# Early cross-attention stage in the phase sequence, and the engine split of the sine-argument work in the last FFN and of the value-block copy in masked attention

A Trainium2 kernel in raw Bass, reviewed for correctness before it was run.

## The reference

~~~python
import numpy as np
import jax
import jax.numpy as jnp
def _softmax(x, axis=-1):
    return jax.nn.softmax(x, axis=axis)
def _gelu(x):
    return jax.nn.gelu(x, approximate=True)
def _silu(x):
    return jax.nn.silu(x)
def _sigmoid(x):
    return jax.nn.sigmoid(x)
def _layernorm(x, axis=-1, eps=1e-05):
    m = jnp.mean(x, axis=axis, keepdims=True)
    v = jnp.var(x, axis=axis, keepdims=True)
    return (x - m) / jnp.sqrt(v + eps)
def _scatter_add(tgt, idx, src, axis=0):
    return tgt.at[idx].add(src)
def _segment_sum(src, seg, n):
    return jax.ops.segment_sum(src, seg, n)
kernel_name = 'mk_xattn_ffn_d2_seqx_r4_8facd6'
def setup_inputs(seed: int=0):
    np.random.seed(seed)
    _w = jnp.asarray
    def _rec_inputs():
        import jax
        import jax.numpy as jnp
        _rk = jax.random.key(seed)
        x = 0.002226 + 0.9996 * jax.random.normal(jax.random.fold_in(_rk, 1), (2, 1024, 256), jnp.float32)
        _lenS = 1024 - jax.random.randint(jax.random.fold_in(_rk, 7), (2,), 0, max(1, 1024 // 4) + 1, jnp.int32)
        _lenS2 = 64 - jax.random.randint(jax.random.fold_in(_rk, 8), (2,), 0, max(1, 64 // 4) + 1, jnp.int32)
        _ctx_1024P = jax.random.normal(jax.random.fold_in(_rk, 11), (2, 16, 256), jnp.float32)
        _ctx_1024c = jax.random.dirichlet(jax.random.fold_in(_rk, 511), 0.3 * jnp.ones((16,), jnp.float32), (2, 64))
        _ctx_1024t = jnp.einsum('bsk,bkd->bsd', _ctx_1024c, _ctx_1024P)
        _ctx_1024t = _ctx_1024t * jax.lax.rsqrt(jnp.mean(jnp.square(_ctx_1024t)) + 1e-12) * 0.953939
        ctx_1024 = -0.000125008 + 0.999885 * (_ctx_1024t + 0.3 * jax.random.normal(jax.random.fold_in(_rk, 611), (2, 64, 256), jnp.float32))
        _validS = jnp.arange(1024)[None, :] < _lenS[:, None]
        _validS2 = jnp.arange(64)[None, :] < _lenS2[:, None]
        _causal = jnp.tril(jnp.ones((1024, 1024), dtype=bool))
        mask_BxSxS2_bk0 = jnp.logical_not(jnp.broadcast_to(_validS2[:, None, :], (2, 1024, 64)))
        return (x, ctx_1024, mask_BxSxS2_bk0)
    x, ctx_1024, mask_BxSxS2_bk0 = _rec_inputs()
    def _L0_xattn_setup():
        import jax, jax.numpy as jnp
        import numpy as np
        DIM = 256
        HEADS = 16
        DIM_HEAD = 64
        INNER = HEADS * DIM_HEAD
        EPS = 1e-05
        def _layernorm(x, w, b):
            m = jnp.mean(x, axis=-1, keepdims=True)
            v = jnp.mean(jnp.square(x - m), axis=-1, keepdims=True)
            return (x - m) * jax.lax.rsqrt(v + EPS) * w + b
        key = jax.random.key(seed)
        ks = jax.random.split(key, 9)
        B, N, L = (8, 1024, 64)
        x = jax.random.normal(ks[0], (B, N, DIM), dtype=jnp.float32)
        latents = jax.random.normal(ks[1], (B, L, DIM), dtype=jnp.float32)
        s = 1.0 / np.sqrt(DIM)
        Wq = jax.random.normal(ks[2], (DIM, INNER), dtype=jnp.float32) * s
        Wkv = jax.random.normal(ks[3], (DIM, 2 * INNER), dtype=jnp.float32) * s
        Wo = jax.random.normal(ks[4], (INNER, DIM), dtype=jnp.float32) * (1.0 / np.sqrt(INNER))
        ln1_w = jnp.ones((DIM,), jnp.float32)
        ln1_b = jnp.zeros((DIM,), jnp.float32)
        ln2_w = jnp.ones((DIM,), jnp.float32)
        ln2_b = jnp.zeros((DIM,), jnp.float32)
        return {'x': x, 'latents': latents, 'Wq': Wq, 'Wkv': Wkv, 'Wo': Wo, 'ln1_w': ln1_w, 'ln1_b': ln1_b, 'ln2_w': ln2_w, 'ln2_b': ln2_b}
    _L0_xattn_all = _L0_xattn_setup()
    _L0_xattn_in = {k: v for k, v in _L0_xattn_all.items() if k in ('Wq', 'Wkv', 'Wo', 'ln1_w', 'ln1_b', 'ln2_w', 'ln2_b')}
    del _L0_xattn_all
    def _L0_ffn_setup():
        import jax, jax.numpy as jnp
        import numpy as np
        B, L, D, H, E, TOP_K = (4, 512, 256, 1024, 8, 2)
        LN_EPS = 1e-05
        key = jax.random.key(seed)
        ks = jax.random.split(key, 8)
        x = jax.random.normal(ks[0], (B, L, D), dtype=jnp.float32)
        gate_w = jax.random.normal(ks[1], (D, E), dtype=jnp.float32) / np.sqrt(D)
        w1 = jax.random.normal(ks[2], (E, D, H), dtype=jnp.float32) / np.sqrt(D)
        b1 = jnp.zeros((E, H), dtype=jnp.float32)
        w2 = jax.random.normal(ks[3], (E, H, D), dtype=jnp.float32) / np.sqrt(H)
        b2 = jnp.zeros((E, D), dtype=jnp.float32)
        gamma = jnp.ones((D,), dtype=jnp.float32)
        beta = jnp.zeros((D,), dtype=jnp.float32)
        return {'x': x, 'gate_w': gate_w, 'w1': w1, 'b1': b1, 'w2': w2, 'b2': b2, 'gamma': gamma, 'beta': beta}
    _L0_ffn_all = _L0_ffn_setup()
    _L0_ffn_in = {k: v for k, v in _L0_ffn_all.items() if k in ('gate_w', 'w1', 'b1', 'w2', 'b2', 'gamma', 'beta')}
    del _L0_ffn_all
    def _L1_xattn_setup():
        import jax, jax.numpy as jnp
        import numpy as np
        NUM_HEADS = 16
        def softmax1(attn):
            padded = jnp.pad(attn, ((0, 0), (0, 0), (0, 0), (0, 1)))
            return jax.nn.softmax(padded, axis=-1)[..., :-1]
        key = jax.random.key(seed)
        ks = jax.random.split(key, 7)
        B, N, M, C = (2, 256, 1024, 256)
        x = jax.random.normal(ks[0], (B, N, C), dtype=jnp.float32)
        context = jax.random.normal(ks[1], (B, M, C), dtype=jnp.float32)
        mask = jax.random.randint(ks[2], (B, N, M), 0, 2) > 0
        s = 1.0 / np.sqrt(C)
        Wq = jax.random.normal(ks[3], (C, C), dtype=jnp.float32) * s
        Wkv = jax.random.normal(ks[4], (C, 2 * C), dtype=jnp.float32) * s
        Wproj = jax.random.normal(ks[5], (C, C), dtype=jnp.float32) * s
        bproj = jnp.zeros((C,), dtype=jnp.float32)
        return {'x': x, 'context': context, 'mask': mask, 'Wq': Wq, 'Wkv': Wkv, 'Wproj': Wproj, 'bproj': bproj}
    _L1_xattn_all = _L1_xattn_setup()
    _L1_xattn_in = {k: v for k, v in _L1_xattn_all.items() if k in ('Wq', 'Wkv', 'Wproj', 'bproj')}
    del _L1_xattn_all
    def _L1_ffn_setup():
        import jax, jax.numpy as jnp
        import numpy as np
        B, S, D_MODEL, D_FF = (4, 512, 256, 1024)
        def _quantum_transform(hidden, theta, w_real, w_imag):
            imag = w_imag * jnp.sin(theta + hidden * 0.1)
            quantum_phase = jnp.cos(theta) * w_real + jnp.sin(theta) * w_imag
            return hidden + quantum_phase * imag * 0.1
        key = jax.random.key(seed)
        ks = jax.random.split(key, 8)
        return {'x': jax.random.normal(ks[0], (B, S, D_MODEL), dtype=jnp.float32), 'W1': jax.random.normal(ks[1], (D_MODEL, D_FF), dtype=jnp.float32) * (1.0 / np.sqrt(D_MODEL)), 'b1': jnp.zeros((D_FF,), dtype=jnp.float32), 'quantum_phases': jax.random.normal(ks[2], (D_FF,), dtype=jnp.float32) * (2.0 * np.pi), 'quantum_weights_real': jax.random.normal(ks[3], (D_FF,), dtype=jnp.float32) * 0.1, 'quantum_weights_imag': jax.random.normal(ks[4], (D_FF,), dtype=jnp.float32) * 0.1, 'W2': jax.random.normal(ks[5], (D_FF, D_MODEL), dtype=jnp.float32) * (1.0 / np.sqrt(D_FF)), 'b2': jnp.zeros((D_MODEL,), dtype=jnp.float32)}
    _L1_ffn_all = _L1_ffn_setup()
    _L1_ffn_in = {k: v for k, v in _L1_ffn_all.items() if k in ('W1', 'b1', 'quantum_phases', 'quantum_weights_real', 'quantum_weights_imag', 'W2', 'b2')}
    del _L1_ffn_all
    return {'x': x, 'ctx_1024': ctx_1024, 'mask_BxSxS2_bk0': mask_BxSxS2_bk0, 'L0_xattn_Wq': _L0_xattn_in['Wq'], 'L0_xattn_Wkv': _L0_xattn_in['Wkv'], 'L0_xattn_Wo': _L0_xattn_in['Wo'], 'L0_xattn_ln1_w': _L0_xattn_in['ln1_w'], 'L0_xattn_ln1_b': _L0_xattn_in['ln1_b'], 'L0_xattn_ln2_w': _L0_xattn_in['ln2_w'], 'L0_xattn_ln2_b': _L0_xattn_in['ln2_b'], 'L0_ffn_gate_w': _L0_ffn_in['gate_w'], 'L0_ffn_w1': _L0_ffn_in['w1'], 'L0_ffn_b1': _L0_ffn_in['b1'], 'L0_ffn_w2': _L0_ffn_in['w2'], 'L0_ffn_b2': _L0_ffn_in['b2'], 'L0_ffn_gamma': _L0_ffn_in['gamma'], 'L0_ffn_beta': _L0_ffn_in['beta'], 'L1_xattn_Wq': _L1_xattn_in['Wq'], 'L1_xattn_Wkv': _L1_xattn_in['Wkv'], 'L1_xattn_Wproj': _L1_xattn_in['Wproj'], 'L1_xattn_bproj': _L1_xattn_in['bproj'], 'L1_ffn_W1': _L1_ffn_in['W1'], 'L1_ffn_b1': _L1_ffn_in['b1'], 'L1_ffn_quantum_phases': _L1_ffn_in['quantum_phases'], 'L1_ffn_quantum_weights_real': _L1_ffn_in['quantum_weights_real'], 'L1_ffn_quantum_weights_imag': _L1_ffn_in['quantum_weights_imag'], 'L1_ffn_W2': _L1_ffn_in['W2'], 'L1_ffn_b2': _L1_ffn_in['b2']}
def reference(x, ctx_1024, mask_BxSxS2_bk0, L0_xattn_Wq, L0_xattn_Wkv, L0_xattn_Wo, L0_xattn_ln1_w, L0_xattn_ln1_b, L0_xattn_ln2_w, L0_xattn_ln2_b, L0_ffn_gate_w, L0_ffn_w1, L0_ffn_b1, L0_ffn_w2, L0_ffn_b2, L0_ffn_gamma, L0_ffn_beta, L1_xattn_Wq, L1_xattn_Wkv, L1_xattn_Wproj, L1_xattn_bproj, L1_ffn_W1, L1_ffn_b1, L1_ffn_quantum_phases, L1_ffn_quantum_weights_real, L1_ffn_quantum_weights_imag, L1_ffn_W2, L1_ffn_b2):
    import jax
    import jax.numpy as jnp
    def _L0_xattn_ref(x, latents, Wq, Wkv, Wo, ln1_w, ln1_b, ln2_w, ln2_b):
        import jax, jax.numpy as jnp
        import numpy as np
        DIM = 256
        HEADS = 16
        DIM_HEAD = 64
        INNER = HEADS * DIM_HEAD
        EPS = 1e-05
        def _layernorm(x, w, b):
            m = jnp.mean(x, axis=-1, keepdims=True)
            v = jnp.mean(jnp.square(x - m), axis=-1, keepdims=True)
            return (x - m) * jax.lax.rsqrt(v + EPS) * w + b
        B, L, _ = latents.shape
        xn = _layernorm(x, ln1_w, ln1_b)
        ln = _layernorm(latents, ln2_w, ln2_b)
        q = ln @ Wq
        kv_input = jnp.concatenate([xn, ln], axis=-2)
        kv = kv_input @ Wkv
        k, v = jnp.split(kv, 2, axis=-1)
        def heads(t):
            b, s, _ = t.shape
            return t.reshape(b, s, HEADS, DIM_HEAD).transpose(0, 2, 1, 3)
        q, k, v = (heads(q), heads(k), heads(v))
        scale = 1.0 / np.sqrt(np.sqrt(DIM_HEAD))
        logits = jnp.einsum('bhld,bhsd->bhls', q * scale, k * scale)
        w = jax.nn.softmax(logits.astype(jnp.float32), axis=-1).astype(logits.dtype)
        out = jnp.einsum('bhls,bhsd->bhld', w, v)
        out = out.transpose(0, 2, 1, 3).reshape(B, L, INNER)
        return out @ Wo
    def _L0_ffn_ref(x, gate_w, w1, b1, w2, b2, gamma, beta):
        import jax, jax.numpy as jnp
        import numpy as np
        B, L, D, H, E, TOP_K = (4, 512, 256, 1024, 8, 2)
        LN_EPS = 1e-05
        residual = x
        mu = jnp.mean(x, axis=-1, keepdims=True)
        var = jnp.mean(jnp.square(x - mu), axis=-1, keepdims=True)
        xn = (x - mu) * jax.lax.rsqrt(var + LN_EPS) * gamma + beta
        probs = jax.nn.softmax(jnp.einsum('bld,de->ble', xn, gate_w), axis=-1)
        w, idx = jax.lax.top_k(probs, TOP_K)
        w = w / jnp.sum(w, axis=-1, keepdims=True)
        cw = jnp.sum(w[..., None] * jax.nn.one_hot(idx, E, dtype=x.dtype), axis=2)
        h = jax.nn.gelu(jnp.einsum('bld,edh->eblh', xn, w1) + b1[:, None, None, :], approximate=False)
        out_e = jnp.einsum('eblh,ehd->ebld', h, w2) + b2[:, None, None, :]
        output = jnp.einsum('ble,ebld->bld', cw, out_e)
        return output + residual
    def _L1_xattn_ref(x, context, mask, Wq, Wkv, Wproj, bproj):
        import jax, jax.numpy as jnp
        import numpy as np
        NUM_HEADS = 16
        def softmax1(attn):
            padded = jnp.pad(attn, ((0, 0), (0, 0), (0, 0), (0, 1)))
            return jax.nn.softmax(padded, axis=-1)[..., :-1]
        B, N, C = x.shape
        M = context.shape[1]
        H = NUM_HEADS
        d = C // H
        scale = d ** (-0.5)
        q = (x @ Wq).reshape(B, N, H, d).transpose(0, 2, 1, 3)
        kv = (context @ Wkv).reshape(B, M, 2, H, d)
        k = kv[:, :, 0].transpose(0, 2, 1, 3)
        v = kv[:, :, 1].transpose(0, 2, 1, 3)
        attn = jnp.einsum('bhnd,bhmd->bhnm', q, k) * scale
        neg = -jnp.finfo(attn.dtype).max
        attn = jnp.where(mask[:, None, :, :], neg, attn)
        attn = softmax1(attn)
        out = jnp.einsum('bhnm,bhmd->bhnd', attn, v)
        out = out.transpose(0, 2, 1, 3).reshape(B, N, C)
        return out @ Wproj + bproj
    def _L1_ffn_ref(x, W1, b1, quantum_phases, quantum_weights_real, quantum_weights_imag, W2, b2):
        import jax, jax.numpy as jnp
        import numpy as np
        B, S, D_MODEL, D_FF = (4, 512, 256, 1024)
        def _quantum_transform(hidden, theta, w_real, w_imag):
            imag = w_imag * jnp.sin(theta + hidden * 0.1)
            quantum_phase = jnp.cos(theta) * w_real + jnp.sin(theta) * w_imag
            return hidden + quantum_phase * imag * 0.1
        hidden = jnp.einsum('bsd,df->bsf', x, W1) + b1
        q = _quantum_transform(hidden, quantum_phases, quantum_weights_real, quantum_weights_imag)
        act = jax.nn.relu(q)
        return jnp.einsum('bsf,fd->bsd', act, W2) + b2
    x = x + _L0_xattn_ref(ctx_1024, _layernorm(x, axis=-1), L0_xattn_Wq, L0_xattn_Wkv, L0_xattn_Wo, L0_xattn_ln1_w, L0_xattn_ln1_b, L0_xattn_ln2_w, L0_xattn_ln2_b)
    x = x + _L0_ffn_ref(_layernorm(x, axis=-1), L0_ffn_gate_w, L0_ffn_w1, L0_ffn_b1, L0_ffn_w2, L0_ffn_b2, L0_ffn_gamma, L0_ffn_beta)
    x = x + _L1_xattn_ref(_layernorm(x, axis=-1), ctx_1024, mask_BxSxS2_bk0, L1_xattn_Wq, L1_xattn_Wkv, L1_xattn_Wproj, L1_xattn_bproj)
    x = x + _L1_ffn_ref(_layernorm(x, axis=-1), L1_ffn_W1, L1_ffn_b1, L1_ffn_quantum_phases, L1_ffn_quantum_weights_real, L1_ffn_quantum_weights_imag, L1_ffn_W2, L1_ffn_b2)
    return x
_drawn_inputs = setup_inputs
def setup_inputs(seed=0):
    import zlib
    import numpy as np
    out = dict(_drawn_inputs(seed))
    spreads = {'L0_xattn_ln1_w': (1.0, 0.6),
     'L0_xattn_ln1_b': (0.0, 0.38),
     'L0_xattn_ln2_w': (1.0, 0.2),
     'L0_xattn_ln2_b': (0.0, 0.1),
     'L0_ffn_b1': (0.0, 0.325),
     'L0_ffn_b2': (0.0, 0.1),
     'L0_ffn_gamma': (1.0, 0.2),
     'L0_ffn_beta': (0.0, 0.1),
     'L1_xattn_bproj': (0.0, 0.1),
     'L1_ffn_b1': (0.0, 0.1),
     'L1_ffn_b2': (0.0, 0.1)}
    factors = {'L1_ffn_quantum_phases': 29.837,
     'L1_ffn_quantum_weights_real': 64.0,
     'L1_ffn_quantum_weights_imag': 24.127}
    for name, (base, spread) in spreads.items():
        noise = np.random.default_rng([zlib.crc32(name.encode()), seed]).standard_normal(out[name].shape)
        drawn = base * np.exp(spread * noise) if base else spread * noise
        out[name] = jnp.asarray(drawn.astype(out[name].dtype))
    for name, factor in factors.items():
        out[name] = (out[name] * factor).astype(out[name].dtype)
    return out
~~~

## The kernel before

This version gave wrong values:

~~~text
output 0 (2, 1024, 256): relative error 1.899e-01 (under 2e-2 is asked for); farthest at (1, 269, 142): 1.1503649950027466 for 4.176735877990723
~~~

Parts that the change does not touch are left out, as marked.

~~~python
from contextlib import ExitStack
import numpy as np
import concourse.bass as bass
from concourse import mybir
P = 128
BATCH, TOK, D = 2, 1024, 256
CTX = 64
TILES = BATCH * TOK // P
TPB = TOK // P
DC = D // P
EPS = 1e-5
HEADS0, DH0 = 16, 64
INNER = HEADS0 * DH0
PAIRS = HEADS0 // 2
KEYS = TOK + CTX
KCH = TPB + 1
QUADS = 4
FF = 1024
E = 8
SLOT_TILES = 2 * (TILES + E // 2)
ROUND = 12582912.0
LEAD = 8
STEPS = 4 * QUADS
ALU = mybir.AluOpType
ACT = mybir.ActivationFunctionType
AX = mybir.AxisListType
# ... lines 27 to 31 left out
class Sems:
    def __init__(self, nc, ctx):
        self.nc, self.ctx = nc, ctx
    def __call__(self, name):
        return self.ctx.enter_context(self.nc.semaphore(name))
def layer_norm_transposed(nc, tag, x, h, ps, ident, affine, out_t, nested, add_residual, keep_rows=False):
    with ExitStack() as ctx:
        sb = lambda n, s, dt=F32: ctx.enter_context(nc.sbuf_tensor(f"{tag}_{n}", s, dt))
        sem = lambda n: ctx.enter_context(nc.semaphore(f"{tag}_{n}"))
# ... lines 41 to 124 left out
VECTORS = [("L0_xattn_ln1_w", D), ("L0_xattn_ln1_b", D), ("L0_xattn_ln2_w", D), ("L0_xattn_ln2_b", D),
           ("L0_ffn_gamma", D), ("L0_ffn_beta", D), ("L1_ffn_b1", FF), ("L1_ffn_quantum_phases", FF),
           ("L1_ffn_quantum_weights_real", FF), ("L1_ffn_quantum_weights_imag", FF)]
VROWS = sum(n // P for _, n in VECTORS)
# ... lines 129 to 134 left out
def load_and_prepare(nc, a, x_sb, ctx_sb, ctx_t, ctx_ln_t, ident, ps, vecs):
    with ExitStack() as ctx:
        sb = lambda n, s, dt=F32: ctx.enter_context(nc.sbuf_tensor(f"prep_{n}", s, dt))
        sem = lambda n: ctx.enter_context(nc.semaphore(f"prep_{n}"))
# ... lines 139 to 146 left out
        def _(sp):
            sp.dma_start(ctx_sb[:], a["ctx_1024"].rearrange("b s d -> (b s) d")).then_inc(ctx_loaded, 16)
            sp.dma_start(x_sb[:], a["x"].rearrange("b (t p) d -> p (b t) d", p=P)).then_inc(x_loaded, 16)
            for name, (r0, r1) in vector_columns().items():
                sp.dma_start(vrows[r0:r1, :], a[name].rearrange("(c p) -> c p", p=P)).then_inc(vec_loaded, 16)
            sp.wait_ge(x_loaded, 16)
        @block.gpsimd
        def _(pool):
            nc.gpsimd.memset(ident[:], 0.0).then_inc(id_zero, 1)
            nc.gpsimd.memset(neghalf[:], -0.5).then_inc(id_zero, 1)
            pool.wait_ge(id_zero, 2)
# ... lines 158 to 172 left out
        def _(pe):
            pe.wait_ge(id_ready, 1)
            pe.wait_ge(ctx_loaded, 16)
            for c in range(DC):
                nc.tensor.transpose(ps[:, 0, c * P:(c + 1) * P], ctx_sb[:, c * P:(c + 1) * P], ident[:]).then_inc(turned, 1)
            pe.wait_ge(vec_loaded, 16 * len(VECTORS))
            nc.tensor.transpose(ps[:, 2, 0:VROWS], vrows[:, :], ident[0:VROWS, 0:VROWS]).then_inc(turned, 1)
            pe.wait_ge(step, 4)
            for c in range(DC):
                nc.tensor.transpose(ps[:, 1, c * P:(c + 1) * P], cn[:, c * P:(c + 1) * P], ident[:]).then_inc(turned, 1)
        @block.scalar
        def _(act):
# ... lines 185 to 196 left out
def perceiver_attention(nc, a, x_sb, ln_t, ctx_ln_t, ident, ps):
    psf = ps[:, :, :].rearrange("p b n -> p (b n)")
    with ExitStack() as ctx:
        sb = lambda n, s, dt=F32: ctx.enter_context(nc.sbuf_tensor(f"at_{n}", s, dt))
        sem = lambda n: ctx.enter_context(nc.semaphore(f"at_{n}"))
# ... lines 202 to 221 left out
        TB, OB = 6, 7
# ... lines 223 to 229 left out
        def _(pool):
# ... lines 231 to 233 left out
            with pool.Fori(0, BATCH) as b:
                pool.wait_ge(v_proj, b * (3 * PAIRS))
                nc.gpsimd.tensor_copy(lnb[:, :, 0:TOK], ln_t[:, :, ds(b * TOK, TOK)]).then_inc(batch_copied, 1)
                nc.gpsimd.tensor_copy(lnb[:, :, TOK:KEYS], ctx_ln_t[:, :, ds(b * CTX, CTX)]).then_inc(batch_copied, 1)
                with pool.Fori(0, PAIRS) as p:
                    it = b * PAIRS + p
# ... lines 240 to 244 left out
        def _(pe):
# ... lines 246 to 267 left out
            pe.wait_ge(ones_set, 2)
            with pe.Fori(0, BATCH) as b:
                with pe.Fori(0, PAIRS) as p:
                    it = b * PAIRS + p
                    pe.wait_ge(batch_copied, b * 2 + 2)
                    pe.wait_ge(x_added, b * TPB)
                    pe.wait_ge(w_staged, it * 3 + 3)
                    pe.wait_ge(exp_done, it * STEPS)
# ... lines 276 to 327 left out
                for i in range(TPB):
                    if i >= 4:
                        pe.wait_ge(x_added, b * TPB + i - 3)
                    for pr in range(PAIRS):
                        mm = nc.tensor.matmul(ps[:, i % 4, 0:D], ot[:, pr, i * P:(i + 1) * P], wo[:, pr, :],
# ... lines 333 to 335 left out
        def _(act):
            with act.Fori(0, BATCH) as b:
                with act.Fori(0, PAIRS) as p:
                    it = b * PAIRS + p
                    act.wait_ge(q_proj, it + 1)
# ... lines 341 to 359 left out
        def _(dve):
# ... lines 361 to 373 left out
            dve.wait_ge(ones_set, 2)
            with dve.Fori(0, BATCH) as b:
                with dve.Fori(0, PAIRS) as p:
                    it = b * PAIRS + p
                    dve.wait_ge(pv_done, it * QUADS)
# ... lines 379 to 405 left out
                for i in range(TPB):
                    dve.wait_ge(wo_done, b * TPB + i + 1)
                    nc.vector.tensor_tensor(x_sb[:, b * TPB + i, :], ps[:, i % 4, 0:D], x_sb[:, b * TPB + i, :],
                                            ALU.add).then_inc(x_added, 1)
            dve.wait_ge(x_added, BATCH * TPB)
def route(nc, a, outer, xn_t, h, ps):
    slots = nc.dram_tensor("slot_rows", [SLOT_TILES * P, D], F32, kind="Internal").ap()
    results = nc.dram_tensor("slot_results", [SLOT_TILES * P, D], F32, kind="Internal").ap()
    keep = lambda n, s, dt=F32: outer.enter_context(nc.sbuf_tensor(f"moe_{n}", s, dt, side="right"))
# ... lines 415 to 418 left out
    with ExitStack() as c1:
        zero = c1.enter_context(nc.sbuf_tensor("moe_zero", [P, D], F32))
        zeroed, zset, scattered = (c1.enter_context(nc.semaphore(f"moe_{n}")) for n in ("zeroed", "zset", "scattered"))
# ... lines 422 to 438 left out
    return slots, results, slot, share, tile_expert
def run_experts(nc, a, x_sb, ident, ps, gamma, beta, tables):
    slots, results, slot, share, tile_expert = tables
    expert_tiles(nc, a, ident, ps, gamma, beta, slots, results, tile_expert)
    combine(nc, x_sb, slot, share, results)
def gather_route(nc, a, xn_t, ps, slot, share, tile_expert):
    with ExitStack() as ctx:
        sb = lambda n, s, dt=F32: ctx.enter_context(nc.sbuf_tensor(f"rt_{n}", s, dt))
        sem = lambda n: ctx.enter_context(nc.semaphore(f"rt_{n}"))
        gw = sb("gw", [P, DC, E])
        TE = [P, TILES, E]
# ... lines 450 to 493 left out
        def _(dve):
# ... lines 495 to 501 left out
            V = nc.vector
# ... lines 503 to 536 left out
            step(V.tensor_scalar(padded[:], inclusive[:, TILES - 1, :], 1.0 / P, 127.0 / P - 0.5 + 0.5 / P, ALU.mult, ALU.add))
            step(V.tensor_scalar(padded[:], padded[:], ROUND, None, ALU.add))
            step(V.tensor_scalar(padded[:], padded[:], ROUND, float(P), ALU.subtract, ALU.mult))
            step(V.tensor_copy(escan[0][:], padded[:]))
            es, s = 0, 1
# ... lines 542 to 554 left out
            SE = [P, SLOT_TILES, E]
# ... lines 556 to 559 left out
def expert_tiles(nc, a, ident, ps, gamma, beta, slots, results, tile_expert):
    with ExitStack() as ctx:
        sb = lambda n, s, dt=F32: ctx.enter_context(nc.sbuf_tensor(f"ex_{n}", s, dt))
        sem = lambda n: ctx.enter_context(nc.semaphore(f"ex_{n}"))
        FC = FF // P
# ... lines 565 to 569 left out
        xt = sb("xt", [P, 2, DC, P])
        hid = sb("hid", [P, 2, FF])
        hid_t = sb("hid_t", [P, 2, FC, P])
        y = sb("y", [P, 2, D])
# ... lines 574 to 578 left out
        XB, HB, TB, YB = 0, 1, 5, 7
        NT = SLOT_TILES
        block = ctx.enter_context(nc.Block())
        @block.sync
        def _(sp):
            for s in rows_loaded + b1_loaded + b2_loaded + stored:
                sp.sem_inc(s, LEAD)
            w1_src = a["L0_ffn_w1"].rearrange("e (c p) h -> p e c h", p=P)
            w2_src = a["L0_ffn_w2"].rearrange("e (f p) d -> p e f d", p=P)
# ... lines 588 to 602 left out
            for j in range(2):
                load(j, j, False)
            with sp.Fori(1, NT // 2) as u:
                for j in range(2):
                    load(u * 2 + j, j, True)
# ... lines 608 to 613 left out
        def _(pe):
            for s in (x_turned, h_done, g_turned, y_done):
                pe.sem_inc(s, LEAD)
            def turn_rows(s, u, j):
                pe.wait_ge(rows_loaded[j], (u + 1) * 16 + LEAD)
                pe.wait_ge(x_evac, s * DC + LEAD)
                for c in range(DC):
                    mm = nc.tensor.transpose(ps[:, XB, c * P:(c + 1) * P], rows[:, j, c * P:(c + 1) * P], ident[:])
                mm.then_inc(x_turned, 1)
            def first_layer(s, j):
# ... lines 624 to 632 left out
            def turn_hidden(s, j):
# ... lines 634 to 636 left out
                for f in range(FC):
                    mm = nc.tensor.transpose(ps[:, TB + f // 4, (f % 4) * P:(f % 4) * P + P],
                                             hid[:, j, f * P:(f + 1) * P], ident[:])
                    if f % 4 == 3:
                        mm.then_inc(g_turned, 1)
# ... lines 642 to 659 left out
            first_layer(0, 0)
            with pe.Fori(0, NT // 2 - 1) as u:
                step(u * 2, 0, (u * 2 + 1, u, 1))
                step(u * 2 + 1, 1, (u * 2 + 2, u + 1, 0))
# ... lines 664 to 666 left out
        def _(act):
            for s in (x_evac, h_act, g_evac_act):
                act.sem_inc(s, LEAD)
            def rows_out(s, j):
                act.wait_ge(x_turned, s + 1 + LEAD)
# ... lines 672 to 675 left out
            def gelu(s, j):
                act.wait_ge(h_biased, s + 1 + LEAD)
                nc.scalar.activation(hid[:, j, :], hid[:, j, :], ACT.Gelu).then_inc(h_act, 1)
            def hidden_out(s, j):
                act.wait_ge(g_turned, s * 2 + 1 + LEAD)
# ... lines 681 to 690 left out
            gelu(0, 0)
            with act.Fori(0, NT // 2 - 1) as u:
                step(u * 2, 0, (u * 2 + 1, 1))
                step(u * 2 + 1, 1, (u * 2 + 2, 0))
# ... lines 695 to 697 left out
        def _(dve):
            for s in (h_biased, g_evac_dve, y_biased):
                dve.sem_inc(s, LEAD)
            def add_b1(s, u, j):
                dve.wait_ge(h_done, s + 1 + LEAD)
                dve.wait_ge(b1_loaded[j], (u + 1) * 16 + LEAD)
                dve.wait_ge(g_turned, s * 2 - 2 + LEAD)
                nc.vector.tensor_tensor(hid[:, j, :].rearrange("p (b n) -> p b n", b=2), ps[:, HB + 2 * j:HB + 2 * j + 2, :],
                                        b1r[:, j, :].rearrange("p (b n) -> p b n", b=2), ALU.add).then_inc(h_biased, 1)
            def hidden_out(s, j):
# ... lines 708 to 721 left out
            add_b1(0, 0, 0)
            with dve.Fori(0, NT // 2 - 1) as u:
                step(u * 2, u, 0, (u * 2 + 1, u, 1))
                step(u * 2 + 1, u, 1, (u * 2 + 2, u + 1, 0))
            step(NT - 2, NT // 2 - 1, 0, (NT - 1, NT // 2 - 1, 1))
            step(NT - 1, NT // 2 - 1, 1, None)
def combine(nc, x_sb, slot, share, results):
    with ExitStack() as ctx:
        NBUF = 4
        got = ctx.enter_context(nc.sbuf_tensor("cb_got", [P, NBUF, D], F32))
        gathered = [ctx.enter_context(nc.semaphore(f"cb_gathered{i}")) for i in range(NBUF)]
        added = ctx.enter_context(nc.semaphore("cb_added"))
# ... lines 734 to 743 left out
        def _(dve):
            for n in range(2 * TILES):
                t = n // 2
                dve.wait_ge(gathered[n % NBUF], 16 * (n // NBUF + 1))
                if n % 2:
                    dve.wait_ge(added, n)
                nc.vector.scalar_tensor_tensor(x_sb[:, t, :], got[:, n % NBUF, :], share[n % 2][:, t:t + 1],
                                               x_sb[:, t, :], ALU.mult, ALU.add).then_inc(added, 1)
            dve.wait_ge(added, 2 * TILES)
def masked_attention(nc, a, x_sb, h_t, ctx_t, ident, ps):
    HEADS, DH, HALF = 16, 16, 8
    with ExitStack() as ctx:
        sb = lambda n, s, dt=F32: ctx.enter_context(nc.sbuf_tensor(f"ma_{n}", s, dt))
        sem = lambda n: ctx.enter_context(nc.semaphore(f"ma_{n}"))
# ... lines 758 to 764 left out
        kt = sb("kt", [P, 2, P])
        v_diag = sb("v_diag", [P, BATCH, HEADS // 2, P])
        vb = sb("vb", [P, HEADS // 2, P])
        qt = sb("qt", [P, 2, 512])
        score = sb("score", [P, 2, HEADS, CTX])
# ... lines 770 to 773 left out
        w_loaded, m_loaded, const, dupd, kv_done, k_out, v_out, prep = (sem(n) for n in (
            "w_loaded", "m_loaded", "const", "dupd", "kv_done", "k_out", "v_out", "prep"))
        vb_ready, q_done, q_evac, s_done, capped, shifted, exped, rec, summed, normed, t_done = (sem(n) for n in (
            "vb_ready", "q_done", "q_evac", "s_done", "capped", "shifted", "exped", "rec", "summed", "normed", "t_done"))
        t_act, t_dve, o_done, o_evac, p_done, x_added, etop_done = (sem(n) for n in (
            "t_act", "t_dve", "o_done", "o_evac", "p_done", "x_added", "etop_done"))
        FMAX = float(np.finfo(np.float32).max)
        block = ctx.enter_context(nc.Block())
        @block.sync
        def _(sp):
            sp.dma_start(wkv[:], a["L1_xattn_Wkv"].rearrange("(c p) n -> p c n", p=P)).then_inc(w_loaded, 16)
            sp.dma_start(wq[:], a["L1_xattn_Wq"].rearrange("(c p) n -> p c n", p=P)).then_inc(w_loaded, 16)
            sp.dma_start(wp[:], a["L1_xattn_Wproj"].rearrange("(c p) n -> p c n", p=P)).then_inc(w_loaded, 16)
            sp.dma_start(mask[:], a["mask_BxSxS2_bk0"].rearrange("b (t p) k -> p (b t) k", p=P)).then_inc(m_loaded, 16)
            sp.dma_start(bproj[:], a["L1_xattn_bproj"].partition_broadcast(P)).then_inc(m_loaded, 16)
        @block.gpsimd
        def _(pool):
            pool.sem_inc(normed, LEAD)
            pool.sem_inc(vb_ready, LEAD)
            nc.gpsimd.memset(hmask[:], 1.0).then_inc(const, 1)
            nc.gpsimd.memset(v_diag[:, :, :, :], 0.0).then_inc(const, 1)
            pool.wait_ge(const, 2)
            nc.gpsimd.affine_select(out=hmask[:], in_=hmask[:], compare_op=ALU.is_ge, fill=0.0, base=0,
                                    pattern=[[-DH, HALF]], channel_multiplier=1).then_inc(const, 1)
            pool.wait_ge(const, 3)
            nc.gpsimd.affine_select(out=hmask[:], in_=hmask[:], compare_op=ALU.is_ge, fill=0.0, base=DH - 1,
                                    pattern=[[DH, HALF]], channel_multiplier=-1).then_inc(const, 1)
            pool.wait_ge(v_out, BATCH * HEADS)
            with pool.Fori(0, BATCH) as b:
                pool.wait_ge(o_done, b * 2 + LEAD)
                nc.gpsimd.tensor_scalar(vb[:, :, :], v_diag[:, b, :, :], 1.0, 1.0, ALU.mult, ALU.mult).then_inc(vb_ready, 1)
                with pool.Fori(0, 2) as g2:
                    for j in range(4):
                        n = (b * 2 + g2) * 4 + j
                        pool.wait_ge(summed, n + 1 + LEAD)
                        nc.gpsimd.tensor_tensor(score[:, j % 2], score[:, j % 2],
                                                den[:, j % 2, :].unsqueeze(2).to_broadcast([P, HEADS, CTX]),
                                                ALU.mult).then_inc(normed, 1)
        @block.tensor
        def _(pe):
            for s in (q_done, s_done, t_done, o_done, p_done):
                pe.sem_inc(s, LEAD)
            pe.wait_ge(w_loaded, 48)
            for m in range(2):
                for c in range(DC):
                    mm = nc.tensor.matmul(ps[:, 0, m * P:(m + 1) * P], wkv[:, c, m * P:(m + 1) * P], ctx_t[:, c, :],
                                          start=(c == 0), stop=(c == DC - 1))
            mm.then_inc(kv_done, 1)
            pe.wait_ge(dupd, DC)
            for b in range(BATCH):
                for c in range(DC):
                    mm = nc.tensor.matmul(ps[:, 1 + b, 0:D], ctx2[:, c, b, :, :].rearrange("p r k -> p (r k)"),
                                          wkv[:, c, D:2 * D], start=(c == 0), stop=(c == DC - 1))
            mm.then_inc(kv_done, 1)
            pe.wait_ge(k_out, 5)
            pe.wait_ge(v_out, BATCH * HEADS)
            with pe.Fori(0, BATCH) as b:
                with pe.Fori(0, 2) as g2:
                    g = b * 2 + g2
                    def scores(j):
# ... lines 834 to 840 left out
                    pe.wait_ge(o_evac, g * 2 + LEAD)
                    pe.wait_ge(vb_ready, b + 1 + LEAD)
                    for m in range(2):
                        for c in range(DC):
                            mm = nc.tensor.matmul(ps[:, m, :], wq[:, c, m * P:(m + 1) * P], h_t[:, c, ds(g * 512, 512)],
                                                  start=(c == 0), stop=(c == DC - 1))
                    mm.then_inc(q_done, 1)
                    pe.wait_ge(q_evac, g + 1 + LEAD)
                    scores(0)
                    scores(1)
                    for j in range(4):
# ... lines 852 to 854 left out
                        pe.wait_ge(t_dve, n + LEAD)
                        pe.wait_ge(x_added, g * 4 + LEAD)
                        for k in range(HEADS // 2):
                            mm = nc.tensor.transpose(ps[:, 6 + k // 4, (k % 4) * P:(k % 4) * P + P],
                                                     score[:, j % 2, 2 * k:2 * k + 2, :].rearrange("p h k -> p (h k)"), ident[:])
                        mm.then_inc(t_done, 1)
                        if j + 2 < 4:
# ... lines 862 to 864 left out
                    for k in range(HEADS // 2):
                        mm = nc.tensor.matmul(ps[:, k // 4, :], vb[:, k, :], pt[:, k, :], start=(k % 4 == 0), stop=(k % 4 == 3))
                    mm.then_inc(o_done, 1)
                    pe.wait_ge(o_evac, g * 2 + 2 + LEAD)
                    for j in range(4):
                        if j >= 2:
                            pe.wait_ge(x_added, g * 4 + j - 1 + LEAD)
                        for c in range(DC):
                            mm = nc.tensor.matmul(ps[:, 6 + j % 2, 0:D], ot[:, c, j * P:(j + 1) * P], wp[:, c, :],
# ... lines 874 to 876 left out
        def _(act):
            for s in (q_evac, exped, etop_done, t_act, o_evac):
                act.sem_inc(s, LEAD)
            for c in range(DC):
                nc.scalar.activation(ctx2[:, c], ctx_t[:, c, :].rearrange("p (b k) -> p b k", b=BATCH).unsqueeze(2)
                                     .to_broadcast([P, BATCH, 2, CTX]), ACT.Copy).then_inc(dupd, 1)
            act.wait_ge(kv_done, 1)
            nc.scalar.activation(kt[:, :, :], ps[:, 0, 0:2 * P].rearrange("p (m k) -> p m k", m=2), ACT.Copy).then_inc(k_out, 1)
            with act.Fori(0, BATCH) as b:
                with act.Fori(0, 2) as g2:
                    g = b * 2 + g2
                    act.wait_ge(q_done, g + 1 + LEAD)
                    act.wait_ge(s_done, g * 4 + LEAD)
                    nc.scalar.activation(qt[:, :, :], ps[:, 0:2, :], ACT.Copy).then_inc(q_evac, 1)
# ... lines 891 to 904 left out
        def _(dve):
            for s in (capped, shifted, summed, t_dve, x_added):
                dve.sem_inc(s, LEAD)
            V = nc.vector
            dve.wait_ge(m_loaded, 32)
            V.tensor_scalar(cap[:, :, :], mask[:, :, :].bitcast(U8), -2.0, 1.0, ALU.mult, ALU.add).then_inc(prep, 1)
            V.tensor_tensor(x_sb[:, :, :], x_sb[:, :, :], bproj[:, :].unsqueeze(1).to_broadcast([P, TILES, D]),
                            ALU.add).then_inc(prep, 1)
            dve.wait_ge(prep, 2)
# ... lines 914 to 924 left out
            for b in range(BATCH):
                for h in range(HEADS):
                    r = slice(CTX * (h % 2), CTX * (h % 2) + CTX)
                    col = (h % HALF) * DH
                    V.tensor_copy(v_diag[r, b, h // 2, col:col + DH], ps[r, 1 + b, h * DH:(h + 1) * DH]).then_inc(v_out, 1)
            with dve.Fori(0, BATCH) as b:
                with dve.Fori(0, 2) as g2:
                    g = b * 2 + g2
                    def shift(j):
# ... lines 934 to 962 left out
                    for j in range(4):
                        dve.wait_ge(p_done, g * 4 + j + 1 + LEAD)
                        row = x_sb[:, ds(g * 4 + j, 1), :]
                        V.tensor_tensor(row, ps[:, 6 + j % 2, 0:D].unsqueeze(1), row, ALU.add).then_inc(x_added, 1)
            dve.wait_ge(x_added, TILES + LEAD)
def phase_ffn(nc, a, x_sb, h_t, vecs, ps):
    FC, SLOTS, G = FF // P, 4, TILES // 4
    INV2PI = float(np.float32(1 / (2 * np.pi)))
    TWO_PI_HI = 6.28125
    TWO_PI_LO = 2 * np.pi - TWO_PI_HI
    PI_IN = float(np.nextafter(np.float32(np.pi), np.float32(0)))
    b1, theta, wr, wi = (vecs[n] for n in ("L1_ffn_b1", "L1_ffn_quantum_phases", "L1_ffn_quantum_weights_real",
                                           "L1_ffn_quantum_weights_imag"))
    with ExitStack() as ctx:
        sb = lambda n, s, dt=F32: ctx.enter_context(nc.sbuf_tensor(f"ff_{n}", s, dt))
        sem = lambda n: ctx.enter_context(nc.semaphore(f"ff_{n}"))
        w1, w2, b2 = sb("w1", [P, DC, FF]), sb("w2", [P, FC, D]), sb("b2", [P, D])
        red, cosv, sinv, coef = (sb(n, [P, FC]) for n in ("red", "cosv", "sinv", "coef"))
        hid, arg, turns, mixed = (sb(n, [P, SLOTS, 512]) for n in ("hid", "arg", "turns", "mixed"))
        w_loaded, small, s_act = sem("w_loaded"), sem("small"), sem("s_act")
        h_done, h_out, arg_done, k_rough, k_done, r_step, r_done, sin_done, q_done, relu_done, y_done, x_added = (
            sem(n) for n in ("h_done", "h_out", "arg_done", "k_rough", "k_done", "r_step", "r_done", "sin_done",
                             "q_done", "relu_done", "y_done", "x_added"))
        block = ctx.enter_context(nc.Block())
        @block.sync
# ... lines 988 to 992 left out
        def _(pe):
            for s in (h_done, y_done):
                pe.sem_inc(s, LEAD)
            pe.wait_ge(w_loaded, 48)
            with pe.Fori(0, G) as g:
                for n in range(FC + 4):
                    if n < FC:
                        pe.wait_ge(h_out, g * FC + (n - 3) + LEAD)
                        for c in range(DC):
                            mm = nc.tensor.matmul(ps[:, n % 4, :], w1[:, c, n * P:(n + 1) * P], h_t[:, c, ds(g * 512, 512)],
                                                  start=(c == 0), stop=(c == DC - 1))
                        mm.then_inc(h_done, 1)
                    if n >= 4:
                        f = n - 4
                        pe.wait_ge(relu_done, g * FC + f + 1 + LEAD)
                        if f == 0:
                            pe.wait_ge(x_added, g * 4 + LEAD)
                        for j in range(4):
                            mm = nc.tensor.matmul(ps[:, 4 + j, 0:D], mixed[:, f % SLOTS, j * P:(j + 1) * P], w2[:, f, :],
                                                  start=(f == 0), stop=(f == FC - 1))
                        mm.then_inc(y_done, 1)
        @block.scalar
        def _(act):
            for s in (h_out, k_done, sin_done, relu_done):
                act.sem_inc(s, LEAD)
            act.wait_ge(small, 6)
            nc.scalar.activation(sinv[:], red[:], ACT.Sin).then_inc(s_act, 1)
            nc.scalar.activation(cosv[:], cosv[:], ACT.Sin).then_inc(s_act, 1)
            with act.Fori(0, G) as g:
                for n in range(FC + 3):
                    if n < FC:
                        act.wait_ge(h_done, g * FC + n + 1 + LEAD)
                        act.wait_ge(q_done, g * FC + n - 3 + LEAD)
                        nc.scalar.activation(hid[:, n % SLOTS, :], ps[:, n % 4, :], ACT.Identity,
                                             bias=b1[:, n:n + 1]).then_inc(h_out, 1)
                    if 1 <= n <= FC:
                        f = n - 1
                        act.wait_ge(k_rough, g * FC + f + 1 + LEAD)
                        nc.scalar.activation(turns[:, f % SLOTS, :], turns[:, f % SLOTS, :], ACT.Copy,
                                             bias=-ROUND).then_inc(k_done, 1)
                    if 2 <= n <= FC + 1:
                        f = n - 2
                        act.wait_ge(r_done, g * FC + f + 1 + LEAD)
                        nc.scalar.activation(arg[:, f % SLOTS, :], arg[:, f % SLOTS, :], ACT.Sin).then_inc(sin_done, 1)
                    if n >= 3:
                        f = n - 3
                        act.wait_ge(q_done, g * FC + f + 1 + LEAD)
                        nc.scalar.activation(mixed[:, f % SLOTS, :], mixed[:, f % SLOTS, :], ACT.Relu).then_inc(relu_done, 1)
        @block.gpsimd
        def _(pool):
            for s in (arg_done, k_rough):
                pool.sem_inc(s, LEAD)
            with pool.Fori(0, G) as g:
                for n in range(FC):
                    s = n % SLOTS
                    pool.wait_ge(h_out, g * FC + n + 1 + LEAD)
                    pool.wait_ge(q_done, g * FC + n - 3 + LEAD)
                    nc.gpsimd.tensor_scalar(arg[:, s, :], hid[:, s, :], 0.1, theta[:, n:n + 1], ALU.mult, ALU.add).then_inc(arg_done, 1)
                    pool.wait_ge(arg_done, g * FC + n + 1 + LEAD)
                    nc.gpsimd.tensor_scalar(turns[:, s, :], arg[:, s, :], INV2PI, ROUND, ALU.mult, ALU.add).then_inc(k_rough, 1)
        @block.vector
        def _(dve):
            for s in (r_step, r_done, q_done, x_added):
                dve.sem_inc(s, LEAD)
            V = nc.vector
            n_small = [0]
            def step(ins):
                n_small[0] += 1
                ins.then_inc(small, 1)
                dve.wait_ge(small, n_small[0])
            step(V.tensor_scalar(red[:], theta, INV2PI, ROUND, ALU.mult, ALU.add))
            step(V.tensor_scalar(red[:], red[:], ROUND, None, ALU.subtract))
            step(V.scalar_tensor_tensor(coef[:], red[:], -TWO_PI_HI, theta, ALU.mult, ALU.add))
            step(V.scalar_tensor_tensor(red[:], red[:], -TWO_PI_LO, coef[:], ALU.mult, ALU.add))
            step(V.tensor_scalar(red[:], red[:], -PI_IN, PI_IN, ALU.max, ALU.min))
            V.tensor_scalar(coef[:], red[:], -1.0, None, ALU.mult).then_inc(s_act, 1)
            dve.wait_ge(s_act, 1)
            V.tensor_tensor(cosv[:], coef[:], red[:], ALU.min).then_inc(s_act, 1)
            dve.wait_ge(s_act, 2)
            step(V.tensor_scalar(cosv[:], cosv[:], float(np.pi / 2), None, ALU.add))
            dve.wait_ge(s_act, 4)
            step(V.tensor_tensor(cosv[:], cosv[:], wr, ALU.mult))
            step(V.tensor_tensor(sinv[:], sinv[:], wi, ALU.mult))
            step(V.tensor_tensor(coef[:], cosv[:], sinv[:], ALU.add))
            step(V.scalar_tensor_tensor(coef[:], coef[:], 0.1, wi, ALU.mult, ALU.mult))
            dve.wait_ge(w_loaded, 48)
            step(V.tensor_tensor(x_sb[:, :, :], x_sb[:, :, :], b2[:, :].unsqueeze(1).to_broadcast([P, TILES, D]), ALU.add))
            with dve.Fori(0, G) as g:
                for n in range(1, FC + 3):
                    if n <= FC:
                        f = n - 1
                        s = f % SLOTS
                        dve.wait_ge(k_done, g * FC + f + 1 + LEAD)
                        V.scalar_tensor_tensor(arg[:, s, :], turns[:, s, :], -TWO_PI_HI, arg[:, s, :], ALU.mult, ALU.add).then_inc(r_step, 1)
                        dve.wait_ge(r_step, g * (2 * FC) + 2 * f + 1 + LEAD)
                        V.scalar_tensor_tensor(arg[:, s, :], turns[:, s, :], -TWO_PI_LO, arg[:, s, :], ALU.mult, ALU.add).then_inc(r_step, 1)
                        dve.wait_ge(r_step, g * (2 * FC) + 2 * f + 2 + LEAD)
                        V.tensor_scalar(arg[:, s, :], arg[:, s, :], -PI_IN, PI_IN, ALU.max, ALU.min).then_inc(r_done, 1)
                    if n >= 3:
                        f = n - 3
                        s = f % SLOTS
                        dve.wait_ge(sin_done, g * FC + f + 1 + LEAD)
                        dve.wait_ge(y_done, g * FC + f - 3 + LEAD)
                        V.scalar_tensor_tensor(mixed[:, s, :], arg[:, s, :], coef[:, f:f + 1], hid[:, s, :], ALU.mult,
                                               ALU.add).then_inc(q_done, 1)
                for j in range(4):
                    dve.wait_ge(y_done, g * FC + FC + LEAD)
                    row = x_sb[:, ds(g * 4 + j, 1), :]
                    V.tensor_tensor(row, ps[:, 4 + j, 0:D].unsqueeze(1), row, ALU.add).then_inc(x_added, 1)
            dve.wait_ge(x_added, TILES + LEAD)
def store_out(nc, out, x_sb):
    with ExitStack() as ctx:
        stored = ctx.enter_context(nc.semaphore("stored"))
        block = ctx.enter_context(nc.Block())
        @block.sync
        def _(sp):
            sp.dma_start(out.rearrange("b (t p) d -> p (b t) d", p=P), x_sb[:]).then_inc(stored, 16)
            sp.wait_ge(stored, 16)
STAGES = 1
def build(nc, a, out):
    with ExitStack() as ctx:
        sb = lambda n, s, dt=F32: ctx.enter_context(nc.sbuf_tensor(n, s, dt))
        ps = ctx.enter_context(nc.psum_tensor("ps", [P, 8, 512], F32))
        ident = sb("ident", [P, P])
        x_sb = sb("x_sb", [P, TILES, D])
        ctx_sb = sb("ctx_sb", [P, D])
        ctx_t = sb("ctx_t", [P, DC, P])
        vecs = sb("vecs", [P, VROWS])
        aff = {n: vecs[:, r0:r1] for n, (r0, r1) in vector_columns().items()}
        with ExitStack() as c0:
            ctx_ln_t = c0.enter_context(nc.sbuf_tensor("ctx_ln_t", [P, DC, P], F32))
            ln_t = c0.enter_context(nc.sbuf_tensor("ln_t", [P, DC, TILES * P], F32))
            load_and_prepare(nc, a, x_sb, ctx_sb, ctx_t, ctx_ln_t, ident, ps, vecs)
            with nc.sbuf_tensor("h0", [P, TILES, D], F32) as h:
                layer_norm_transposed(nc, "ln0", x_sb, h, ps, ident, (aff["L0_xattn_ln2_w"], aff["L0_xattn_ln2_b"]),
                                      ln_t, nested=True, add_residual=False)
        with ExitStack() as c1:
            with nc.sbuf_tensor("h1", [P, TILES, D], F32) as h, nc.sbuf_tensor("xn_t", [P, DC, TILES * P], F32) as xn_t:
                layer_norm_transposed(nc, "ln1", x_sb, h, ps, ident, (aff["L0_ffn_gamma"], aff["L0_ffn_beta"]), xn_t,
                                      nested=True, add_residual=True, keep_rows=True)
                tables = route(nc, a, c1, xn_t, h, ps)
            run_experts(nc, a, x_sb, ident, ps, aff["L0_ffn_gamma"], aff["L0_ffn_beta"], tables)
        with nc.sbuf_tensor("h2_t", [P, DC, TILES * P], F32) as h_t:
            layer_norm_transposed(nc, "ln2", x_sb, None, ps, ident, None, h_t, nested=False, add_residual=False)
            masked_attention(nc, a, x_sb, h_t, ctx_t, ident, ps)
        with nc.sbuf_tensor("h3_t", [P, DC, TILES * P], F32) as h_t:
            layer_norm_transposed(nc, "ln3", x_sb, None, ps, ident, None, h_t, nested=False, add_residual=False)
            phase_ffn(nc, a, x_sb, h_t, aff, ps)
        store_out(nc, out, x_sb)
NAMES = ['x', 'ctx_1024', 'mask_BxSxS2_bk0', 'L0_xattn_Wq', 'L0_xattn_Wkv', 'L0_xattn_Wo', 'L0_xattn_ln1_w',
         'L0_xattn_ln1_b', 'L0_xattn_ln2_w', 'L0_xattn_ln2_b', 'L0_ffn_gate_w', 'L0_ffn_w1', 'L0_ffn_b1', 'L0_ffn_w2',
         'L0_ffn_b2', 'L0_ffn_gamma', 'L0_ffn_beta', 'L1_xattn_Wq', 'L1_xattn_Wkv', 'L1_xattn_Wproj', 'L1_xattn_bproj',
         'L1_ffn_W1', 'L1_ffn_b1', 'L1_ffn_quantum_phases', 'L1_ffn_quantum_weights_real',
         'L1_ffn_quantum_weights_imag', 'L1_ffn_W2', 'L1_ffn_b2']
def kernel(**inputs):
    import concourse.bacc as bacc
    from concourse.bass_utils import run_bass_kernel_spmd
    nc = bacc.Bacc("TRN2", target_bir_lowering=False, num_devices=1)
    arrays, handles = {}, {}
    for name in NAMES:
        v = np.ascontiguousarray(inputs[name])
        if v.dtype == np.bool_:
            v = v.view(np.int32)
        arrays[f"in_{name}"] = v
        handles[name] = nc.dram_tensor(f"in_{name}", v.shape, mybir.dt.from_np(v.dtype), kind="ExternalInput").ap()
    out = nc.dram_tensor("out_0", (BATCH, TOK, D), F32, kind="ExternalOutput").ap()
# ... lines 1159 to 1162 left out
~~~

## The change

The kernel runs four residual stages over an `x_sb` that stays resident in SBUF. This version calls `perceiver_attention` between the first layer norm and the expert stage, so that the first residual is added before routing. In `phase_ffn` the affine argument `0.1*hidden + theta` and its rough turn count move from GpSimd to VectorE, interleaved with the range reduction already there. The per-batch copy of `v_diag` into `vb` becomes a plain GpSimd `tensor_copy`.

~~~diff
--- before.py
+++ after.py
@@ -800,9 +800,9 @@
                                     pattern=[[DH, HALF]], channel_multiplier=-1).then_inc(const, 1)
             pool.wait_ge(v_out, BATCH * HEADS)
             with pool.Fori(0, BATCH) as b:
                 pool.wait_ge(o_done, b * 2 + LEAD)
-                nc.gpsimd.tensor_scalar(vb[:, :, :], v_diag[:, b, :, :], 1.0, 1.0, ALU.mult, ALU.mult).then_inc(vb_ready, 1)
+                nc.gpsimd.tensor_copy(vb[:, :, :], v_diag[:, b, :, :]).then_inc(vb_ready, 1)
                 with pool.Fori(0, 2) as g2:
                     for j in range(4):
                         n = (b * 2 + g2) * 4 + j
                         pool.wait_ge(summed, n + 1 + LEAD)
@@ -1037,23 +1037,11 @@
                     if n >= 3:
                         f = n - 3
                         act.wait_ge(q_done, g * FC + f + 1 + LEAD)
                         nc.scalar.activation(mixed[:, f % SLOTS, :], mixed[:, f % SLOTS, :], ACT.Relu).then_inc(relu_done, 1)
-        @block.gpsimd
-        def _(pool):
-            for s in (arg_done, k_rough):
-                pool.sem_inc(s, LEAD)
-            with pool.Fori(0, G) as g:
-                for n in range(FC):
-                    s = n % SLOTS
-                    pool.wait_ge(h_out, g * FC + n + 1 + LEAD)
-                    pool.wait_ge(q_done, g * FC + n - 3 + LEAD)
-                    nc.gpsimd.tensor_scalar(arg[:, s, :], hid[:, s, :], 0.1, theta[:, n:n + 1], ALU.mult, ALU.add).then_inc(arg_done, 1)
-                    pool.wait_ge(arg_done, g * FC + n + 1 + LEAD)
-                    nc.gpsimd.tensor_scalar(turns[:, s, :], arg[:, s, :], INV2PI, ROUND, ALU.mult, ALU.add).then_inc(k_rough, 1)
         @block.vector
         def _(dve):
-            for s in (r_step, r_done, q_done, x_added):
+            for s in (arg_done, k_rough, r_step, r_done, q_done, x_added):
                 dve.sem_inc(s, LEAD)
             V = nc.vector
             n_small = [0]
             def step(ins):
@@ -1077,10 +1065,16 @@
             step(V.scalar_tensor_tensor(coef[:], coef[:], 0.1, wi, ALU.mult, ALU.mult))
             dve.wait_ge(w_loaded, 48)
             step(V.tensor_tensor(x_sb[:, :, :], x_sb[:, :, :], b2[:, :].unsqueeze(1).to_broadcast([P, TILES, D]), ALU.add))
             with dve.Fori(0, G) as g:
-                for n in range(1, FC + 3):
-                    if n <= FC:
+                for n in range(FC + 3):
+                    if n < FC:
+                        s = n % SLOTS
+                        dve.wait_ge(h_out, g * FC + n + 1 + LEAD)
+                        V.tensor_scalar(arg[:, s, :], hid[:, s, :], 0.1, theta[:, n:n + 1], ALU.mult, ALU.add).then_inc(arg_done, 1)
+                        dve.wait_ge(arg_done, g * FC + n + 1 + LEAD)
+                        V.tensor_scalar(turns[:, s, :], arg[:, s, :], INV2PI, ROUND, ALU.mult, ALU.add).then_inc(k_rough, 1)
+                    if 1 <= n <= FC:
                         f = n - 1
                         s = f % SLOTS
                         dve.wait_ge(k_done, g * FC + f + 1 + LEAD)
                         V.scalar_tensor_tensor(arg[:, s, :], turns[:, s, :], -TWO_PI_HI, arg[:, s, :], ALU.mult, ALU.add).then_inc(r_step, 1)
@@ -1125,8 +1119,9 @@
             load_and_prepare(nc, a, x_sb, ctx_sb, ctx_t, ctx_ln_t, ident, ps, vecs)
             with nc.sbuf_tensor("h0", [P, TILES, D], F32) as h:
                 layer_norm_transposed(nc, "ln0", x_sb, h, ps, ident, (aff["L0_xattn_ln2_w"], aff["L0_xattn_ln2_b"]),
                                       ln_t, nested=True, add_residual=False)
+            perceiver_attention(nc, a, x_sb, ln_t, ctx_ln_t, ident, ps)
         with ExitStack() as c1:
             with nc.sbuf_tensor("h1", [P, TILES, D], F32) as h, nc.sbuf_tensor("xn_t", [P, DC, TILES * P], F32) as xn_t:
                 layer_norm_transposed(nc, "ln1", x_sb, h, ps, ident, (aff["L0_ffn_gamma"], aff["L0_ffn_beta"]), xn_t,
                                       nested=True, add_residual=True, keep_rows=True)
~~~

## The check

The check is the build for the chip, then a run in the instruction-level simulator with its race detector on. The run must end, and the outputs must be finite and agree with the reference within bounds. The ways it can end:

A. it passes
B. a data race: two accesses to the same memory (SBUF, PSUM or DRAM) that nothing orders, a PSUM bank conflict among them
C. a semaphore race: a wait that different increments can meet, or an increment or clear that is not ordered with a wait and can change what the wait sees
D. deadlock or hang: instructions wait on each other for ever, whether the build finds the cycle, the simulator stops, or the run times out
E. NaN or inf turns up in an output or on the way
F. wrong values: finite, but they differ from the reference by more than the check allows
G. a read of memory that was never written or still holds another tile's data, or an access out of bounds
H. the build refuses the kernel: no space, an operand or instruction that the hardware rules do not allow, or a check of the builder such as low-precision accumulation
I. the chip stops the program with an error

## The review, before the run

**Missing stage.** The old `build` computed `ln_t` and `ctx_ln_t` but never called `perceiver_attention`, so the first residual was absent. That residual is roughly a tenth of x, and its absence also shifts the routing. Both fit the reported 0.19 error. The call now sits inside `c0`, where both inputs are alive, and before the `ln1` layer norm reads `x_sb`.

**FFN semaphore owners.** `arg_done` and `k_rough` get LEAD and all their increments from VectorE only. The GpSimd block that used to raise them is gone. Each rises 8 per trip of `g`, which matches `g * FC + n + 1 + LEAD` and ACT's `g * FC + f + 1 + LEAD`.

**Slot reuse of `arg`.** The direct wait on `q_done` was dropped. The `arg` write at n reuses the slot that q(n-4) read.
- VectorE first waits on `h_out` at `g * FC + n + 1 + LEAD`.
- ACT raises that only after `act.wait_ge(q_done, g * FC + n - 3 + LEAD)`, which means q(n-4) has completed. The order is transitive.
- Across trips, n=0 needs f=4 of the previous trip. The wait 8(g+1)-3 counts five q results of that trip, which includes f=4.

**Slot reuse of `turns`.** Both earlier readers are `r_step` operations that VectorE itself waited on. ACT's in-place write was waited on through `k_done`.

**Read-after-write on VectorE.** The Trainium skill's VectorE page says the drain between operations does not make a same-engine dependency safe. The `turns` operation follows `dve.wait_ge(arg_done, ...)`. The first reduction follows `k_done`, which implies that the `turns` operation has finished reading `arg`. The later steps keep their `r_step` waits.

**`hid`.** ACT overwrites it four chunks later, after `q_done`. The argument operation completed earlier on VectorE, so both readers are covered.

**Deadlock in the FFN.**
- VectorE at n now blocks on h_out(n) before reducing n-1.
- ACT reaches h_out(n) after relu(n-4), which needs q(n-4). VectorE does that at its own n-1.
- That q needs sin(n-4), done in ACT's trip n-2.
- h_done(n) needs PE past y(n-5), hence relu(n-5), which ACT does at n-2.
- `y_done` at f-3 only needs y(f-4).
- In the tail, n = 8 to 10 drains q5 to q7. PE then finishes y7, and VectorE adds the four rows.

No cycle appears.

**FFN operands and PSUM.** `theta[:, n:n + 1]` is a [P,1] fp32 scalar on the same partitions. The operations touch SBUF only, so no bank access is added. The ROUND trick already runs on VectorE for `red`, so the numerics are unchanged.

**`vb` copy.** Source and destination are both [128, 8, 128] fp32. The runtime index `b` was already used by the old instruction. `o_done` guards the overwrite and `vb_ready` guards the reads, both unchanged.

**Perceiver attention.** Only part of its body is visible, so it deserves the least trust.
- `lnb` is rewritten after `v_proj` reaches `b * (3 * PAIRS)`, and PE reads it after `batch_copied` reaches `b * 2 + 2`, matching two copies per batch.
- PE starts a batch after `x_added` reaches `b * TPB`.
- In the output projection, bank `i % 4` is reused at i after i-3 additions of that batch, which includes i-4's addition. VectorE waits on `b * TPB + i + 1` before each addition.
- The final `dve.wait_ge(x_added, BATCH * TPB)` closes the phase before `ln1`.
- The hand-over of banks 0 to 3 from scores to projection, the weight staging and the softmax normalisation lie in omitted lines.

**Space.** About 36 KiB per partition is resident during the call. The visible or implied large buffers are tens of KiB each against about 208 KiB usable, so space should not bind.

**Residual numerics.** Top-2 routing can flip on a near tie, but fp32 error should flip few tokens if any. The other stages ran through to finite results in the previous version.

Chances: A 0.82, B 0.05, C 0.02, D 0.02, E 0.01, F 0.05, G 0.01, H 0.02, I 0.00.

Forecast: A.

## The result

The version passed the check.

## Why

**The missing residual.** The earlier run is the main evidence. It ended with finite values and a relative error of 1.899e-01, so every stage it called ran through. Its `build` made `ln_t` and `ctx_ln_t` and closed `c0` without reading either. The change adds `perceiver_attention(nc, a, x_sb, ln_t, ctx_ln_t, ident, ps)` inside `c0`, where both buffers are alive and ahead of the `ln1` layer norm. Inside the call, `dve.wait_ge(x_added, BATCH * TPB)` holds VectorE until all 16 row-tile additions are done.

**New owner of two semaphores.** `for s in (arg_done, k_rough, r_step, r_done, q_done, x_added)` moves the LEAD along with the work. Without that, VectorE's first argument operation would bring `arg_done` to 1. The wait right after it asks for 9, and nothing later could raise it, because VectorE itself is both waiter and only source.

**Loop bounds.** The loop now starts at 0. With the old start at 1, the first increment would bring `arg_done` to 9 while the wait asks for 10, again a stop on VectorE alone. The guard `if 1 <= n <= FC:` matters as much. With the old `n <= FC`, trip n = 0 would take f = -1 and slot 3. Its wait on `k_done` would be met by the LEAD, and it would read `turns` before any write.

**Slot reuse.** The old GpSimd block waited on `q_done` itself; VectorE does not.
- The order comes through ACT, which waits for `q_done` at `g * FC + n - 3 + LEAD` before it raises `h_out` for n.
- That count includes q(n-4), the last reader of the same `arg` slot. VectorE waits for that `h_out` before writing.
- For n = 0 of a later trip, ACT's wait counts five q results of the trip before, so f = 4 is included.
- For n of 4 and more, ACT's relu(n-4), one trip earlier, already waits for the same count, so that wait is not the only link in this order.

**Dependencies within VectorE.** `turns` reads `arg` only after `dve.wait_ge(arg_done, ...)`. The first reduction follows `k_done`, which ACT raises only after `k_rough`. The two subtraction steps keep their `r_step` waits.

**Progress.** At trip n VectorE needs `h_out` for n. ACT gives it after relu(n-4), which needs q(n-4), issued by VectorE at trip n-1. `k_done` for n-1 needs `turns` from trip n-1 and, for n below FC, comes behind ACT's `h_out` for n, which VectorE has already waited for. Each need points to an earlier step.

**`vb` copy.** Multiplying by 1.0 twice and copying give the same fp32 values. `pool.wait_ge(o_done, b * 2 + LEAD)` and PE's wait on `vb_ready` are unchanged.

**What is not settled.** The three edits went in together, and no run has the new call alone. That the absent call made up the whole earlier error is therefore read from the code; its size was never computed. The inner waits of `perceiver_attention` lie partly in omitted lines, so for them only the pass speaks.

## On a chip

The pass does not settle the accuracy of `ACT.Sin` and `ACT.Gelu` on a chip: the skill's ScalarE page says these come from fitted tables with an error budget per function, and nothing shown says whether the simulator evaluates the same tables. The kernel was not run on a chip.

## The review in hindsight

The forecast was right. The step that decided it was reading `build` as a list of calls: it saw that `ln_t` and `ctx_ln_t` were computed and never used, which gives a cause for the earlier wrong values that the change removes.

The second deciding step was to follow the dropped `q_done` wait through ACT ("The order is transitive") and to count it across trips of `g`, rather than take the missing wait for a race. The trip-by-trip deadlock trace was also needed, since VectorE now stands on both sides of the loop with ACT.

One flaw is real but small. "That residual is roughly a tenth of x" has no calculation behind it. The match with 0.19 was asserted; the unused buffers alone carried the argument. The review also did not work out the first trip of the new guard, where f = -1 would have been taken under the old condition.

## What to carry to other kernels

When work moves from one engine to another, move the starting counts of its semaphores too, and recount the first trip of the new loop, guards included. When a wait is dropped, look for the chain through another engine that still implies it, and count that chain across outer trips as well. When a kernel gives finite but wrong values, first check that every stage of the reference is called and that every prepared buffer has a reader.
